# A change to a kernel

A Trainium2 kernel in Tile for eight cores. Each change is traced through the code before it is run; then its result is given, and at the end why.

## The inputs

From the reference program:

~~~python
kernel_name = 'mk_decoder_postln_d1_seqx_r8_0e14db'
~~~

The reference program's inputs, by name, type and shape, before any split over the cores:

~~~text
x: bfloat16 [32, 56, 128]
ctx_1024: bfloat16 [32, 1500, 128]
L0_attn_w_attn: bfloat16 [128, 384]
L0_attn_b_attn: bfloat16 [384]
L0_attn_w_proj: bfloat16 [128, 128]
L0_attn_b_proj: bfloat16 [128]
L0_xattn_wq: bfloat16 [128, 128]
L0_xattn_wk: bfloat16 [128, 128]
L0_xattn_wv: bfloat16 [128, 128]
L0_xattn_wo: bfloat16 [128, 128]
L0_xattn_rel_bias: bfloat16 [32, 16]
L0_ffn_w1_w: bfloat16 [512, 128]
L0_ffn_w1_s: bfloat16 [512]
L0_ffn_w2_w: bfloat16 [512, 128]
L0_ffn_w2_s: bfloat16 [512]
L0_ffn_h1_w: bfloat16 [512, 512]
L0_ffn_h1_s: bfloat16 [512]
L0_ffn_h2_w: bfloat16 [512, 512]
L0_ffn_h2_s: bfloat16 [512]
L0_ffn_w3_w: bfloat16 [128, 512]
L0_ffn_w3_s: bfloat16 [128]
~~~

## The kernel

This version passes the check below.

~~~python
import ml_dtypes
import numpy as np
import concourse.bass as bass
from concourse import mybir
BF = mybir.dt.bfloat16
F32 = mybir.dt.float32
I32 = mybir.dt.int32
ET = mybir.EngineType
ACTF = mybir.ActivationFunctionType
ALU = mybir.AluOpType
AX = mybir.AxisListType
NB, T, D, S, H = 4, 56, 128, 1500, 16
NT, P = 12, 125
EPS = 1e-5
CORES = ("core_a", "core_b", "hbm")
def input_shard_spec():
    spec = {
        "x": (CORES, None, None),
        "ctx_1024": (CORES, None, None),
    }
    for n in ("w1", "w2", "h1", "h2", "w3"):
        spec[f"L0_ffn_{n}_w"] = (CORES, None)
        spec[f"L0_ffn_{n}_s"] = (CORES,)
    return spec
def _bucket(rp):
    b = 16 if rp > 0 else 0
    a = abs(rp)
    if a < 8:
        return b + a
    return b + 7 + sum(a >= lim for lim in (8, 12, 16, 23, 32, 46, 64, 91))
def _consts():
    c = np.zeros((128, 362), np.float32)
    c[:, 0:128] = np.eye(128)
    for t in range(112):
        for s in range(112):
            if t // 56 != s // 56 or s > t:
                c[t, 128 + s] = -1e12
    for p in range(128):
        c[p, 240 + (p % 64) // 8] = 1.0
        c[p, 248 + (p // 8) % 2] = 1.0
    for k in range(56):
        c[k, 250 + 56 + k] = 1.0
    o = np.zeros((128, 308), np.float32)
    for i in range(4):
        for col in range(308):
            o[i * 32 + _bucket(col + 3 - i - 55), col] += 1.0
            o[i * 32 + 31, col] -= 1.0
    return c.astype(ml_dtypes.bfloat16), o.astype(ml_dtypes.bfloat16)
def kernel(tc, ins, outs):
    nc = tc.nc
    c1, c2 = _consts()
    cblob = nc.inline_tensor(c1, name="kconsts")
    oblob = nc.inline_tensor(c2, name="konehot")
    with (
        tc.sbuf_pool(name="cst", bufs=1) as cp,
        tc.sbuf_pool(name="wk", bufs=3) as wp,
        tc.manual_schedule(engines={ET.PE, ET.Activation, ET.DVE}),
    ):
        _body(tc, ins, outs, cp, wp, cblob, oblob)
def _body(tc, ins, outs, cp, wp, cblob, oblob):
    nc = tc.nc
    pe, act, dve, pool, sp = nc.tensor, nc.scalar, nc.vector, nc.gpsimd, nc.sync
    x, ctx = ins["x"], ins["ctx_1024"]
    out = outs[0]
    def sb(shape, name, dt=BF):
        return cp.tile(shape, dt, name=name)
    def load(eng, shape, src, name, dt=BF):
        t = cp.tile(shape, dt, name=name)
        eng.dma_start(out=t[:], in_=src)
        return t
    xn = load(sp, [112, 2, 128], x[:, :, :].rearrange("(j i) t c -> (i t) j c", j=2), "xn")
    cst = load(act, [128, 362], cblob[:, :], "cst")
    wat = load(sp, [128, 384], ins["L0_attn_w_attn"][:, :], "wat")
    batt = load(act, [128, 3], ins["L0_attn_b_attn"][:].rearrange("(k p) -> p k", p=128), "batt")
    wpj = load(sp, [128, 128], ins["L0_attn_w_proj"][:, :], "wpj")
    oneh = load(act, [128, 308], oblob[:, :], "oneh")
    act.preload_act_table_set("natural_log_exp_and_others")
    bprj = load(pool, [1, 128], ins["L0_attn_b_proj"][:].unsqueeze(0), "bprj")
    ident = cst[:, 0:128]
    id112 = cst[0:112, 0:112]
    mask = cst[0:112, 128:240]
    m8 = cst[:, 240:248]
    mpar = cst[:, 248:250]
    shid = cst[0:56, 250:362]
    ctxn = [sb([P, NT, 128], f"ctxn{b}") for b in range(NB)]
    ctxT = [sb([128, NT * P + 4], f"ctxT{b}") for b in range(NB)]
    kT = [sb([128, NT * P + 4], f"kT{b}") for b in range(NB)]
    vaug = [sb([128, NT, 8, 17], f"vaug{b}") for b in range(NB)]
    qbd = [sb([128, 8, 56], f"qbd{b}") for b in range(NB)]
    def load_ctx(b):
        sp.dma_start(out=ctxn[b][:, 0:2, :], in_=ctx[b, 0:250, :].rearrange("(j p) c -> p j c", p=P))
        sp.dma_start(out=ctxn[b][:, 2:12, :], in_=ctx[b, 250:1500, :].rearrange("(p j) c -> p j c", p=P))
    rel4 = sb([128, 64], "rel4")
    dve.memset(rel4[:], 0.0)
    load_ctx(0)
    wkx = load(sp, [128, 128], ins["L0_xattn_wk"][:, :], "wkx")
    wqx = load(sp, [128, 128], ins["L0_xattn_wq"][:, :], "wqx")
    for i in range(4):
        pool.dma_start(out=rel4[32 * i : 32 * i + 32, 16 * i : 16 * i + 16], in_=ins["L0_xattn_rel_bias"][:, :])
    load_ctx(1)
    wvx = load(sp, [128, 128], ins["L0_xattn_wv"][:, :], "wvx")
    won = load(sp, [128, 128], ins["L0_xattn_wo"][:, :], "won")
    w1n = load(sp, [64, 128], ins["L0_ffn_w1_w"][:, :], "w1n")
    w2n = load(sp, [64, 128], ins["L0_ffn_w2_w"][:, :], "w2n")
    h1n = load(sp, [64, 512], ins["L0_ffn_h1_w"][:, :], "h1n")
    h2n = load(sp, [64, 512], ins["L0_ffn_h2_w"][:, :], "h2n")
    w3n = load(sp, [16, 512], ins["L0_ffn_w3_w"][:, :], "w3n")
    load_ctx(2)
    load_ctx(3)
    scl = sb([64, 5], "scl")
    for k, nm in enumerate(("w1", "w2", "h1", "h2", "w3")):
        n = 16 if nm == "w3" else 64
        pool.dma_start(out=scl[0:n, k : k + 1], in_=ins[f"L0_ffn_{nm}_s"][:].unsqueeze(1))
    eps = sb([128, 1], "eps", F32)
    dve.memset(eps[:], EPS)
    ones1 = sb([1, 112], "ones1")
    dve.memset(ones1[:], 1.0)
    NW = 20
    wts = [sb([P, H, 64], f"wt{i}") for i in range(NW)]
    for b in range(NB):
        pool.memset(ctxT[b][:, NT * P :], 0.0)
        pool.memset(kT[b][:, NT * P :], 0.0)
    for b in range(NB):
        pool.memset(vaug[b][:, :, :, 16:17], 1.0)
    for i in range(NW):
        pool.memset(wts[i][:, :, 56:64], 1.0)
    sclf = sb([64, 5], "sclf", F32)
    pool.tensor_copy(sclf[:, 0:4], scl[:, 0:4])
    pool.tensor_copy(sclf[0:16, 4:5], scl[0:16, 4:5])
    for k, w in enumerate((w1n, w2n, h1n, h2n, w3n)):
        n = 16 if k == 4 else 64
        pool.tensor_scalar(w[:], w[:], sclf[0:n, k : k + 1], 1.0, ALU.mult, ALU.mult)
    wom = sb([128, 2, 128], "wom")
    mparf = sb([128, 2], "mparf", F32)
    pool.tensor_copy(mparf[:], mpar)
    for par in range(2):
        pool.tensor_scalar(wom[:, par, :], won[:], mparf[:, par : par + 1], 1.0, ALU.mult, ALU.mult)
    def wt(shape, name, dt=F32):
        return wp.tile(shape, dt, name=name, tag=name)
    def newton(var, n):
        v, y, a = wt([112, 1], "nv")[0:n], wt([112, 1], "ny")[0:n], wt([112, 1], "na")[0:n]
        dve.tensor_scalar(v, var, EPS, None, ALU.add)
        dve.tensor_scalar(y.bitcast(I32), v.bitcast(I32), -0.5, float(0x5F3759DF), ALU.mult, ALU.add)
        for _ in range(2):
            dve.tensor_tensor(a, y, y, ALU.mult)
            dve.scalar_tensor_tensor(a, a, -0.5, v, ALU.mult, ALU.mult)
            dve.scalar_tensor_tensor(y, a, 1.5, y, ALU.add, ALU.mult)
        return y
    def newton_pool(var, n, mean):
        v, y, a = wt([112, 1], "pv_")[0:n], wt([112, 1], "py_")[0:n], wt([112, 1], "pa_")[0:n]
        pool.tensor_scalar(v, var, EPS, 1.0, ALU.add, ALU.mult)
        pool.tensor_scalar(y.bitcast(I32), v.bitcast(I32), -0.5, float(0x5F3759DF), ALU.mult, ALU.add)
        for _ in range(2):
            pool.tensor_tensor(a, y, y, ALU.mult)
            pool.tensor_tensor(a, a, v, ALU.mult)
            pool.tensor_scalar(a, a, -0.5, 1.5, ALU.mult, ALU.add)
            pool.tensor_tensor(y, y, a, ALU.mult)
        return y
    def ln_act(var, n):
        r = wt([112, 1], "lr")[0:n]
        act.activation(r, var, ACTF.Ln, bias=eps[0:n, :])
        act.activation(r, r, ACTF.Exp, scale=-0.5)
        return r
    def stats(src, n):
        st, mv = wt([112, 6], "st"), wt([112, 2], "mv")
        dve.bn_stats(st[0:n], src)
        dve.bn_aggr(mv[0:n], st[0:n])
        return mv
    chp = tc.psum_pool(name="ch", bufs=4)
    flp = tc.psum_pool(name="fl", bufs=4)
    ch_pool, fl_pool = chp.__enter__(), flp.__enter__()
    def ch(shape, dt=F32):
        return ch_pool.tile(shape, dt, name="ch", tag="ch")
    def fl(shape, dt=F32):
        return fl_pool.tile(shape, dt, name="fl", tag="fl")
    x1 = sb([112, 2, 128], "x1")
    x1T = sb([128, 2, 112], "x1T")
    xT = sb([128, 2, 112], "xT")
    rsd = 1.0 / float(np.sqrt(np.float32(128)))
    battf = sb([128, 3], "battf", F32)
    xb = sb([112, 2, 128], "xb", F32)
    vp = sb([112, 2, 128], "vp")
    wvp = sb([128, 128], "wvp")
    wvT = sb([128, 128], "wvT")
    bvb = sb([128, 112], "bvb")
    eb = sb([P, 2, H, 56], "eb")
    qTs = [sb([128, 112], f"qTs{j}") for j in range(2)]
    kTs = [sb([128, 112], f"kTs{j}") for j in range(2)]
    def x_transpose(j):
        tp = ch([128, 112], BF)
        pe.transpose(tp[:], xn[:, j, :], id112)
        dve.tensor_copy(xT[:, j, :], tp[:])
    def attn_qk(j, on_act):
        qk = ch([128, 2, 112])
        for k in range(2):
            pe.matmul(qk[:, k, :], lhsT=wat[:, k * 128 : k * 128 + 128], rhs=xT[:, j, :], start=True, stop=True)
        if on_act:
            act.activation(kTs[j][:], qk[:, 1, :], ACTF.Identity, bias=battf[:, 1:2])
        dve.tensor_scalar(qTs[j][:], qk[:, 0, :], battf[:, 0:1], rsd, ALU.add, ALU.mult)
        if not on_act:
            dve.tensor_scalar(kTs[j][:], qk[:, 1, :], battf[:, 1:2], None, ALU.add)
    nm = [sb([112, 1], f"nm{j}", F32) for j in range(2)]
    sm = [sb([112, 1], f"sm{j}", F32) for j in range(2)]
    rs = [sb([112, 1], f"rs{j}", F32) for j in range(2)]
    pex = [sb([112, 112], f"pex{j}") for j in range(2)]
    yv = [sb([112, 128], f"yv{j}", F32) for j in range(2)]
    def attn_soft(j, mk):
        sps = mk([112, 112])
        pe.matmul(sps[:], lhsT=id112, rhs=mask, start=True, stop=False)
        pe.matmul(sps[:], lhsT=qTs[j][:], rhs=kTs[j][:], start=False, stop=True)
        dve.tensor_reduce(nm[j][:], sps[:], AX.X, ALU.max, negate=True)
        return sps
    def attn_exp(j, sps):
        act.activation(pex[j][:], sps[:], ACTF.Exp, bias=nm[j][:], accum_out=sm[j][:])
    def attn_pT(j, mk):
        tp = mk([112, 112], BF)
        pe.transpose(tp[:], pex[j][:], id112)
        dve.reciprocal(rs[j][:], sm[j][:])
        pT = sb([112, 112], f"pT{j}")
        dve.tensor_copy(pT[:], tp[:])
        return pT
    def attn_av(j, mk, pT):
        ps = mk([112, 128])
        pe.matmul(ps[:], lhsT=pT[:], rhs=vp[:, j, :], start=True, stop=True)
        dve.scalar_tensor_tensor(yv[j][:], ps[:], rs[j][:], xb[:, j, :], ALU.mult, ALU.add)
        return stats(yv[j][:], 112)
    def attn_x1(j, mk, mv, r):
        dve.tensor_scalar(x1[:, j, :], yv[j][:], mv[:, 0:1], r, ALU.subtract, ALU.mult)
        tp = mk([128, 112], BF)
        pe.transpose(tp[:], x1[:, j, :], id112)
        dve.tensor_copy(x1T[:, j, :], tp[:])
    def ctx_tr(mk, b, r):
        n = 8 if r == 0 else 4
        tp = mk([128, 8, 128], BF)
        for i in range(n):
            pe.transpose(tp[:, i, 0:P], ctxn[b][:, r * 8 + i, :], ident[0:P, 0:P])
        dve.tensor_copy(
            ctxT[b][:, r * 8 * P : (r * 8 + n) * P].rearrange("p (i s) -> p i s", s=P), tp[:, 0:n, 0:P]
        )
    def k_proj(mk, b, r, e):
        ps = mk([128, 512])
        pe.matmul(ps[:, 0:500], lhsT=wkx[:], rhs=ctxT[b][:, r * 500 : r * 500 + 500], start=True, stop=True)
        e(kT[b][:, r * 500 : r * 500 + 500], ps[:, 0:500])
    def v_proj(mk, b, r):
        ps = mk([128, 4, 128])
        for i in range(4):
            o = (r * 4 + i) * P
            pe.matmul(ps[:, i, :], lhsT=ctxT[b][:, o : o + 128], rhs=wvx[:], start=True, stop=True)
        dve.tensor_copy(vaug[b][:, r * 4 : r * 4 + 4, :, 0:16], ps[:].rearrange("p i (w e) -> p i w e", e=16))
    def q_proj(mk, b):
        ps = mk([128, 56])
        pe.matmul(ps[:], lhsT=wqx[:], rhs=x1T[:, b // 2, (b % 2) * 56 : (b % 2) * 56 + 56], start=True, stop=True)
        dve.tensor_tensor(
            qbd[b][:],
            ps[:].unsqueeze(1).to_broadcast([128, 8, 56]),
            m8.unsqueeze(2).to_broadcast([128, 8, 56]),
            ALU.mult,
        )
    def near_bias(j, g):
        bp = fl([128, 7, 64])
        for u in range(7):
            base = 52 - 4 * (g * 7 + u) + P * j
            pe.matmul(bp[:, u, :], lhsT=oneh[:, base : base + 128], rhs=rel4[:], start=True, stop=True)
        act.activation(
            eb[:, j, :, g * 28 : g * 28 + 28],
            bp[0:P].rearrange("p u (i h) -> p h (u i)", h=H),
            ACTF.Exp,
        )
    x_transpose(0)
    dve.tensor_copy(battf[:], batt[:])
    attn_qk(0, True)
    tp = fl([128, 128], BF)
    pe.transpose(tp[:], wat[:, 256:384], ident)
    act.copy(wvT[:], tp[:])
    sps = attn_soft(0, ch)
    dve.tensor_copy(bvb[:], batt[:, 2:3].to_broadcast([128, 112]))
    x_transpose(1)
    ps = fl([128, 128])
    pe.matmul(ps[:], lhsT=wvT[:], rhs=wpj[:], start=True, stop=True)
    act.copy(wvp[:], ps[:])
    attn_exp(0, sps)
    ps = fl([112, 2, 128])
    for j in range(2):
        pe.matmul(ps[:, j, :], lhsT=xT[:, j, :], rhs=wvp[:], start=True, stop=True)
    act.copy(vp[:], ps[:])
    pT = attn_pT(0, ch)
    xp = fl([112, 2, 128])
    for j in range(2):
        pe.matmul(xp[:, j, :], lhsT=id112, rhs=xn[:, j, :], start=True, stop=False)
        pe.matmul(xp[:, j, :], lhsT=bvb[:], rhs=wpj[:], start=False, stop=False)
        pe.matmul(xp[:, j, :], lhsT=ones1[:], rhs=bprj[:], start=False, stop=True)
    act.copy(xb[:], xp[:])
    mv = attn_av(0, ch, pT)
    near_bias(0, 0)
    r = ln_act(mv[:, 1:2], 112)
    act.preload_act_table_set("exp_and_others")
    ctx_tr(fl, 0, 0)
    ctx_tr(fl, 0, 1)
    k_proj(fl, 0, 0, act.copy)
    attn_x1(0, ch, mv, r)
    q_proj(ch, 0)
    k_proj(fl, 0, 1, act.copy)
    k_proj(fl, 0, 2, dve.tensor_copy)
    near_bias(0, 1)
    attn_qk(1, False)
    near_bias(1, 0)
    near_bias(1, 1)
    flp.__exit__(None, None, None)
    chp.__exit__(None, None, None)
    mspm = tc.psum_pool(name="ms", bufs=2, reuse_waits="tile")
    scpm = tc.psum_pool(name="sc", bufs=3, reuse_waits="tile")
    msp, scp = mspm.__enter__(), scpm.__enter__()
    def ms(shape, dt=F32):
        return msp.tile(shape, dt, name="ms", tag="ms")
    wmine = sb([128, 704], "wmine")
    wall = sb([128, 11, 8, 64], "wall")
    def ffn_weights():
        tp = ms([128, 704], BF)
        pe.transpose(tp[:, 0:64], w1n[:], ident[0:64, 0:64])
        pe.transpose(tp[:, 64:128], w2n[:], ident[0:64, 0:64])
        for q, w in enumerate((h1n, h2n)):
            for k in range(4):
                o = 128 + q * 256 + k * 64
                pe.transpose(tp[:, o : o + 64], w[:, k * 128 : k * 128 + 128], ident[0:64, 0:64])
        for k in range(4):
            o = 640 + k * 16
            pe.transpose(tp[:, o : o + 16], w3n[:, k * 128 : k * 128 + 128], ident[0:16, 0:16])
        dve.tensor_copy(wmine[:], tp[:])
        with tc.collective(replica_groups=[list(range(8))], shared_outs=[wall[:]], sems=1) as cc:
            cc.remote_dma_broadcast_einops(
                wall[:],
                wmine[:].rearrange("p (k f) -> p k f", f=64),
                remote_sem=cc.sems[0],
                repeat="R p k f -> S p k R f",
            )
            cc.wait_inc(cc.sems[0], 16, acquire=[wall[:]])
    def W12(k, m):
        return wall[:, k, 2 * m : 2 * m + 2, :].rearrange("p r f -> p (r f)")
    def HW(q, k, m):
        return wall[:, 2 + q * 4 + k, 2 * m : 2 * m + 2, :].rearrange("p r f -> p (r f)")
    def W3(k):
        return wall[:, 10, :, k * 16 : k * 16 + 16]
    aT = sb([128, 2, 2, 56], "aT")
    aTu = sb([128, 2, 2, 56], "aTu")
    x2U = [sb([112, 128], "x2U0"), sb([56, 128], "x2U1"), sb([56, 128], "x2U2")]
    x2T = [sb([128, 112], "x2T0"), sb([128, 56], "x2T1"), sb([128, 56], "x2T2")]
    recs = sb([128, NB, 8], "recs", F32)
    pvt = {}
    def fin_norm(b):
        o = pvt.pop(b)
        an = sb([128, 8, 16], f"an{b}")
        dve.reciprocal(recs[:, b, :], o[:, :, 16])
        dve.tensor_tensor(an[:], o[:, :, 0:16], recs[:, b, :].unsqueeze(2).to_broadcast([128, 8, 16]), ALU.mult)
        return an
    def fin_tr(b, mk, an):
        tp = mk([128, 2, 64], BF)
        pe.transpose(tp[:].rearrange("p q t -> p (q t)"), an[:].rearrange("p w d -> p (w d)"), ident)
        dst = aTu[:, :, b, :] if b < 2 else aT[:, b - 2, :, :]
        dve.tensor_copy(dst, tp[:, :, 0:56])
    def finish(b, mk):
        fin_tr(b, mk, fin_norm(b))
    def unit_mm(u, mk):
        n = 112 if u == 0 else 56
        y2 = mk([n, 128])
        pe.matmul(
            y2[:],
            lhsT=id112 if u == 0 else ident[0:112, 56 * (u - 1) : 56 * (u - 1) + 56],
            rhs=x1[:, 0 if u == 0 else 1, :],
            start=True,
            stop=False,
        )
        for par in range(2):
            lhsT = aTu[:, par].rearrange("p b t -> p (b t)") if u == 0 else aT[:, u - 1, par, :]
            pe.matmul(y2[:], lhsT=lhsT, rhs=wom[:, par, :], start=False, stop=(par == 1))
        return y2
    def unit_tr(u, mk):
        n = 112 if u == 0 else 56
        tp = mk([128, n], BF)
        pe.transpose(tp[:], x2U[u][:], ident[0:n, 0:n])
        dve.tensor_copy(x2T[u][:], tp[:])
    ustate = {}
    def unit_a(u):
        n = 112 if u == 0 else 56
        y2 = unit_mm(u, ms)
        y2s = sb([n, 128], f"y2s{u}", F32)
        dve.tensor_copy(y2s[:], y2[:])
        mv = stats(y2s[:], n)
        ustate[u] = (y2s, mv, newton_pool(mv[0:n, 1:2], n, None))
    def unit_b(u):
        n = 112 if u == 0 else 56
        y2s, mv, r = ustate[u]
        dve.tensor_scalar(x2U[u][:], y2s[:], mv[0:n, 0:1], r, ALU.subtract, ALU.mult)
        unit_tr(u, ms)
    hA1 = sb([128, 4, 112], "hA1")
    hp1 = sb([128, 4, 112], "hp1", F32)
    def early_w12(m):
        ps = ms([128, 2, 112])
        for k in range(2):
            pe.matmul(ps[:, k, :], lhsT=W12(k, m), rhs=x2T[0][:], start=True, stop=True)
        e = wt([128, 112], "e")
        act.activation(e[:], ps[:, 0, :], ACTF.Tanh, scale=0.5)
        dve.scalar_tensor_tensor(e[:], e[:], 1.0, ps[:, 0, :], ALU.add, ALU.mult)
        dve.scalar_tensor_tensor(hA1[:, m, :], e[:], 0.5, ps[:, 1, :], ALU.mult, ALU.mult)
    def early_h1(m2):
        ps = ms([128, 2, 112])
        for mm in range(2):
            for k in range(4):
                pe.matmul(ps[:, mm, :], lhsT=HW(0, k, m2 * 2 + mm), rhs=hA1[:, k, :], start=(k == 0), stop=(k == 3))
        dve.tensor_copy(hp1[:, 2 * m2 : 2 * m2 + 2, :], ps[:])
    def scores(g):
        b, i = divmod(g, NT)
        ps = scp.tile([128, 2, 512], F32, name="sc", tag="sc")
        for q in range(2):
            pe.matmul(
                ps[:, q, 0:448],
                lhsT=kT[b][64 * q : 64 * q + 64, i * P : i * P + 128],
                rhs=qbd[b][64 * q : 64 * q + 64].rearrange("p h t -> p (h t)"),
                start=True,
                stop=True,
            )
        w = wts[g % NW]
        act.activation(
            w[:, :, 0:56].rearrange("p (q h) t -> p q h t", q=2),
            ps[0:P, :, 0:448].rearrange("p q (h t) -> p q h t", t=56),
            ACTF.Exp,
        )
        if i < 2:
            dve.tensor_tensor(w[:, :, 0:56], w[:, :, 0:56], eb[:, i], ALU.mult)
    def pv(g):
        b, i = divmod(g, NT)
        if i == 0:
            pvt[b] = ms([128, 8, 17])
        w = wts[g % NW]
        for k in range(8):
            pe.matmul(
                pvt[b][:, k, :],
                lhsT=w[:, 2 * k : 2 * k + 2, :].rearrange("p h t -> p (h t)"),
                rhs=vaug[b][0:P, i, k, :],
                start=(i == 0 and k == 0),
                stop=(i == NT - 1),
                skip_group_check=True,
            )
    st = {}
    def X3():
        st["s"] = attn_soft(1, ms)
        attn_exp(1, st["s"])
    def X5():
        st["pT"] = attn_pT(1, ms)
    def X6():
        st["mv"] = attn_av(1, ms, st["pT"])
        st["r"] = newton_pool(st["mv"][:, 1:2], 112, None)
    def X7():
        attn_x1(1, ms, st["mv"], st["r"])
    def PVs(b, a, c):
        return [lambda g=b * NT + i: pv(g) for i in range(a, c)]
    def Tj(b):
        return [lambda r=r: ctx_tr(ms, b, r) for r in range(2)]
    def Kj(b):
        return [lambda r=r: k_proj(ms, b, r, dve.tensor_copy) for r in range(3)]
    def Vj(b):
        return [lambda r=r: v_proj(ms, b, r) for r in range(3)]
    Qj = [lambda b=b: q_proj(ms, b) for b in range(NB)]
    T1, T2, T3 = Tj(1), Tj(2), Tj(3)
    K1, K2, K3 = Kj(1), Kj(2), Kj(3)
    V0, V1, V2, V3 = Vj(0), Vj(1), Vj(2), Vj(3)
    plan = [
        [T1[0], T1[1]],
        [K1[0], Qj[1]],
        [K1[1], X3],
        [K1[2], X5],
        [X6, V0[0]],
        [V0[1], V0[2]],
        PVs(0, 0, 4) + [T2[0]],
        PVs(0, 4, 8) + [X7, T2[1]],
        PVs(0, 8, 12) + [K2[0], lambda: finish(0, ms)],
        [Qj[2], K2[1]],
        [K2[2], V1[0]],
        [V1[1], V1[2]],
        PVs(1, 0, 4) + [ffn_weights],
        PVs(1, 4, 8) + [T3[0], T3[1]],
        PVs(1, 8, 12) + [K3[0], lambda: finish(1, ms)],
        [Qj[3], K3[1], lambda: unit_a(0)],
        [K3[2], V2[0]],
        [V2[1], V2[2], lambda: unit_b(0)],
        PVs(2, 0, 4) + [lambda: early_w12(0)],
        PVs(2, 4, 8) + [lambda: early_w12(1), lambda: early_w12(2)],
        PVs(2, 8, 12) + [lambda: early_w12(3), lambda: finish(2, ms)],
        [V3[0], lambda: unit_a(1), V3[1], V3[2]] + PVs(3, 0, 4),
        PVs(3, 4, 8) + [lambda: early_h1(0), lambda: unit_b(1)],
        PVs(3, 8, 10) + [lambda: early_h1(1)],
    ]
    for k, jobs in enumerate(plan):
        scores(2 * k)
        scores(2 * k + 1)
        for f in jobs:
            f()
    act.preload_act_table_set("gelu_and_others")
    for f in PVs(3, 10, 12):
        f()
    an3 = fin_norm(3)
    scpm.__exit__(None, None, None)
    mspm.__exit__(None, None, None)
    tlp = tc.psum_pool(name="tl", bufs=8, reuse_waits="tile")
    tl_pool = tlp.__enter__()
    def tl(shape, dt=F32):
        return tl_pool.tile(shape, dt, name="tl", tag="tl")
    hB1 = sb([128, 4, 112], "hB1")
    hC = [sb([128, 4, 112], f"hC{j}") for j in range(2)]
    def w12(u):
        uv = [tl([128, 4, 56]) for _ in range(2)]
        for k in range(2):
            for m in range(4):
                pe.matmul(uv[k][:, m, :], lhsT=W12(k, m), rhs=x2T[u][:], start=True, stop=True)
        th = sb([128, 4, 56], f"th{u}", F32)
        act.activation(th[:], uv[0][:], ACTF.Tanh, scale=0.5)
        return uv, th
    def silu(u, uv, th):
        h = sb([128, 4, 56], f"hA_{u}")
        dve.scalar_tensor_tensor(th[:], th[:], 1.0, uv[0][:], ALU.add, ALU.mult)
        dve.scalar_tensor_tensor(h[:], th[:], 0.5, uv[1][:], ALU.mult, ALU.mult)
        return h
    def hid(q, src, n):
        ps = tl([128, 4, n])
        for m in range(4):
            for k in range(4):
                pe.matmul(ps[:, m, :], lhsT=HW(q, k, m), rhs=src[:, k, :], start=(k == 0), stop=(k == 3))
        return ps
    def w3_out(j):
        y3 = tl([112, 128])
        if j == 0:
            pe.matmul(y3[:], lhsT=id112, rhs=x2U[0][:], start=True, stop=False)
        else:
            pe.matmul(y3[:], lhsT=ident[0:56, 0:112], rhs=x2U[1][:], start=True, stop=False)
            pe.matmul(y3[:], lhsT=shid, rhs=x2U[2][:], start=False, stop=False)
        for k in range(4):
            pe.matmul(y3[:], lhsT=hC[j][:, k, :], rhs=W3(k), start=False, stop=(k == 3))
        return y3
    uv1, th1 = w12(1)
    act.activation(hB1[:], hp1[:], ACTF.Gelu)
    fin_tr(3, tl, an3)
    y2 = unit_mm(2, tl)
    hA_1 = silu(1, uv1, th1)
    mv2 = stats(y2[:], 56)
    r2 = newton(mv2[0:56, 1:2], 56)
    ps = hid(1, hB1, 112)
    act.activation(hC[0][:], ps[:], ACTF.Gelu)
    ps = hid(0, hA_1, 56)
    hB_1 = sb([128, 4, 56], "hB_1")
    act.activation(hB_1[:], ps[:], ACTF.Gelu)
    dve.tensor_scalar(x2U[2][:], y2[:], mv2[0:56, 0:1], r2, ALU.subtract, ALU.mult)
    unit_tr(2, tl)
    uv2, th2 = w12(2)
    y3 = w3_out(0)
    y3s = sb([112, 128], "y3s", F32)
    dve.tensor_copy(y3s[:], y3[:])
    mv3 = stats(y3s[:], 112)
    r3 = newton_pool(mv3[:, 1:2], 112, None)
    hA_2 = silu(2, uv2, th2)
    ps = hid(1, hB_1, 56)
    act.activation(hC[1][:, :, 0:56], ps[:], ACTF.Gelu)
    fin = [sb([112, 128], f"fin{j}") for j in range(2)]
    every = [sb([112, 8, 128], f"every{j}") for j in range(2)]
    outv = out[:, :, :].rearrange("(r j i) t c -> j (i t) r c", j=2, i=2)
    ps = hid(0, hA_2, 56)
    hB_2 = sb([128, 4, 56], "hB_2")
    act.activation(hB_2[:], ps[:], ACTF.Gelu)
    ps = hid(1, hB_2, 56)
    act.activation(hC[1][:, :, 56:112], ps[:], ACTF.Gelu)
    act.preload_act_table_set("natural_log_exp_and_others")
    with tc.collective(replica_groups=[list(range(8))], shared_outs=[e[:] for e in every], sems=2) as cc:
        dve.tensor_scalar(fin[0][:], y3s[:], mv3[:, 0:1], r3, ALU.subtract, ALU.mult)
        cc.remote_dma_broadcast_einops(every[0][:], fin[0][:], remote_sem=cc.sems[0], repeat="R p f -> S p R f")
        cc.wait_inc(cc.sems[0], 16, acquire=[every[0][:]])
        sp.dma_start(out=outv[0], in_=every[0][:])
        y3 = w3_out(1)
        mv = stats(y3[:], 112)
        r = ln_act(mv[:, 1:2], 112)
        dve.tensor_scalar(fin[1][:], y3[:], mv[:, 0:1], r, ALU.subtract, ALU.mult)
        cc.remote_dma_broadcast_einops(every[1][:], fin[1][:], remote_sem=cc.sems[1], repeat="R p f -> S p R f")
        cc.wait_inc(cc.sems[1], 16, acquire=[every[1][:]])
        sp.dma_start(out=outv[1], in_=every[1][:])
    tlp.__exit__(None, None, None)
~~~

## The check

Each version is built for the chip and then run in the instruction-level simulator with its race detector on. The run must end, and the outputs must be finite and agree with the reference within bounds. A version can fail by a data race, a semaphore race, a deadlock, NaN or inf, wrong values, a read of memory that it has not written, or a refusal by the build. The simulator fills memory that was never written with NaN and refuses most reads of bytes that still belong to an earlier tile. Tile gives a tile its slot at its first write; tiles of one tag take their slots in the order in which the code first writes them, while other ready work may be reordered; a deadlock over slots is found when the kernel is built.

## Change 1, to the kernel above

~~~diff
--- before.py
+++ after.py
@@ -36,7 +36,7 @@
             if t // 56 != s // 56 or s > t:
                 c[t, 128 + s] = -1e12
     for p in range(128):
-        c[p, 240 + (p % 64) // 8] = 1.0
+        c[p, 240 + (p % 32) // 8] = 1.0
         c[p, 248 + (p // 8) % 2] = 1.0
     for k in range(56):
         c[k, 250 + 56 + k] = 1.0
@@ -44,7 +44,6 @@
     for i in range(4):
         for col in range(308):
             o[i * 32 + _bucket(col + 3 - i - 55), col] += 1.0
-            o[i * 32 + 31, col] -= 1.0
     return c.astype(ml_dtypes.bfloat16), o.astype(ml_dtypes.bfloat16)
 def kernel(tc, ins, outs):
     nc = tc.nc
@@ -70,53 +69,60 @@
         return t
     xn = load(sp, [112, 2, 128], x[:, :, :].rearrange("(j i) t c -> (i t) j c", j=2), "xn")
     cst = load(act, [128, 362], cblob[:, :], "cst")
+    batt = load(pool, [128, 3], ins["L0_attn_b_attn"][:].rearrange("(k p) -> p k", p=128), "batt")
     wat = load(sp, [128, 384], ins["L0_attn_w_attn"][:, :], "wat")
-    batt = load(act, [128, 3], ins["L0_attn_b_attn"][:].rearrange("(k p) -> p k", p=128), "batt")
-    wpj = load(sp, [128, 128], ins["L0_attn_w_proj"][:, :], "wpj")
-    oneh = load(act, [128, 308], oblob[:, :], "oneh")
+    wpj = load(act, [128, 128], ins["L0_attn_w_proj"][:, :], "wpj")
     act.preload_act_table_set("natural_log_exp_and_others")
     bprj = load(pool, [1, 128], ins["L0_attn_b_proj"][:].unsqueeze(0), "bprj")
     ident = cst[:, 0:128]
     id112 = cst[0:112, 0:112]
     mask = cst[0:112, 128:240]
-    m8 = cst[:, 240:248]
+    m4 = cst[:, 240:244]
     mpar = cst[:, 248:250]
     shid = cst[0:56, 250:362]
     ctxn = [sb([P, NT, 128], f"ctxn{b}") for b in range(NB)]
     ctxT = [sb([128, NT * P + 4], f"ctxT{b}") for b in range(NB)]
     kT = [sb([128, NT * P + 4], f"kT{b}") for b in range(NB)]
     vaug = [sb([128, NT, 8, 17], f"vaug{b}") for b in range(NB)]
-    qbd = [sb([128, 8, 56], f"qbd{b}") for b in range(NB)]
+    qbd = [sb([128, 4, 56], f"qbd{b}") for b in range(NB)]
     def load_ctx(b):
         sp.dma_start(out=ctxn[b][:, 0:2, :], in_=ctx[b, 0:250, :].rearrange("(j p) c -> p j c", p=P))
         sp.dma_start(out=ctxn[b][:, 2:12, :], in_=ctx[b, 250:1500, :].rearrange("(p j) c -> p j c", p=P))
+    rel = sb([128, 2, 16], "rel")
+    relx = sb([128, 16], "relx")
     rel4 = sb([128, 64], "rel4")
-    dve.memset(rel4[:], 0.0)
+    rtab = ins["L0_xattn_rel_bias"]
     load_ctx(0)
     wkx = load(sp, [128, 128], ins["L0_xattn_wk"][:, :], "wkx")
     wqx = load(sp, [128, 128], ins["L0_xattn_wq"][:, :], "wqx")
     for i in range(4):
-        pool.dma_start(out=rel4[32 * i : 32 * i + 32, 16 * i : 16 * i + 16], in_=ins["L0_xattn_rel_bias"][:, :])
+        pool.dma_start(out=rel[32 * i : 32 * i + 32, 0, :], in_=rtab[:, :])
+    pool.dma_start(out=rel[:, 1, :], in_=rtab[31:32, :].to_broadcast([128, 16]))
     load_ctx(1)
     wvx = load(sp, [128, 128], ins["L0_xattn_wv"][:, :], "wvx")
-    won = load(sp, [128, 128], ins["L0_xattn_wo"][:, :], "won")
+    oneh = load(sp, [128, 308], oblob[:, :], "oneh")
     w1n = load(sp, [64, 128], ins["L0_ffn_w1_w"][:, :], "w1n")
     w2n = load(sp, [64, 128], ins["L0_ffn_w2_w"][:, :], "w2n")
     h1n = load(sp, [64, 512], ins["L0_ffn_h1_w"][:, :], "h1n")
     h2n = load(sp, [64, 512], ins["L0_ffn_h2_w"][:, :], "h2n")
     w3n = load(sp, [16, 512], ins["L0_ffn_w3_w"][:, :], "w3n")
     load_ctx(2)
+    won = load(sp, [128, 128], ins["L0_xattn_wo"][:, :], "won")
     load_ctx(3)
     scl = sb([64, 5], "scl")
     for k, nm in enumerate(("w1", "w2", "h1", "h2", "w3")):
         n = 16 if nm == "w3" else 64
         pool.dma_start(out=scl[0:n, k : k + 1], in_=ins[f"L0_ffn_{nm}_s"][:].unsqueeze(1))
     eps = sb([128, 1], "eps", F32)
+    warm = sb([128, 128], "warm")
+    dve.memset(warm[:], 0.0)
     dve.memset(eps[:], EPS)
     ones1 = sb([1, 112], "ones1")
     dve.memset(ones1[:], 1.0)
     NW = 20
     wts = [sb([P, H, 64], f"wt{i}") for i in range(NW)]
+    pool.memset(rel4[:], 0.0)
+    pool.tensor_tensor(rel[:, 0, :], rel[:, 0, :], rel[:, 1, :], ALU.subtract)
     for b in range(NB):
         pool.memset(ctxT[b][:, NT * P :], 0.0)
         pool.memset(kT[b][:, NT * P :], 0.0)
@@ -219,9 +225,11 @@
         pT = sb([112, 112], f"pT{j}")
         dve.tensor_copy(pT[:], tp[:])
         return pT
-    def attn_av(j, mk, pT):
+    def attn_av_mm(j, mk, pT):
         ps = mk([112, 128])
         pe.matmul(ps[:], lhsT=pT[:], rhs=vp[:, j, :], start=True, stop=True)
+        return ps
+    def attn_av_dve(j, ps):
         dve.scalar_tensor_tensor(yv[j][:], ps[:], rs[j][:], xb[:, j, :], ALU.mult, ALU.add)
         return stats(yv[j][:], 112)
     def attn_x1(j, mk, mv, r):
@@ -252,33 +260,38 @@
         pe.matmul(ps[:], lhsT=wqx[:], rhs=x1T[:, b // 2, (b % 2) * 56 : (b % 2) * 56 + 56], start=True, stop=True)
         dve.tensor_tensor(
             qbd[b][:],
-            ps[:].unsqueeze(1).to_broadcast([128, 8, 56]),
-            m8.unsqueeze(2).to_broadcast([128, 8, 56]),
+            ps[:].unsqueeze(1).to_broadcast([128, 4, 56]),
+            m4.unsqueeze(2).to_broadcast([128, 4, 56]),
             ALU.mult,
         )
-    def near_bias(j, g):
-        bp = fl([128, 7, 64])
+    def near_bias(mk, j, g):
+        bp = mk([128, 7, 64])
         for u in range(7):
             base = 52 - 4 * (g * 7 + u) + P * j
             pe.matmul(bp[:, u, :], lhsT=oneh[:, base : base + 128], rhs=rel4[:], start=True, stop=True)
-        act.activation(
+        dve.tensor_copy(
             eb[:, j, :, g * 28 : g * 28 + 28],
             bp[0:P].rearrange("p u (i h) -> p h (u i)", h=H),
-            ACTF.Exp,
         )
+    wps = fl([128, 128])
+    def warmup(n):
+        for _ in range(n):
+            pe.matmul(wps[:], lhsT=warm[:], rhs=warm[:], start=True, stop=True)
+    warmup(26)
     x_transpose(0)
     dve.tensor_copy(battf[:], batt[:])
     attn_qk(0, True)
+    x_transpose(1)
     tp = fl([128, 128], BF)
     pe.transpose(tp[:], wat[:, 256:384], ident)
     act.copy(wvT[:], tp[:])
     sps = attn_soft(0, ch)
+    attn_exp(0, sps)
     dve.tensor_copy(bvb[:], batt[:, 2:3].to_broadcast([128, 112]))
-    x_transpose(1)
     ps = fl([128, 128])
     pe.matmul(ps[:], lhsT=wvT[:], rhs=wpj[:], start=True, stop=True)
     act.copy(wvp[:], ps[:])
-    attn_exp(0, sps)
+    ctx_tr(fl, 0, 0)
     ps = fl([112, 2, 128])
     for j in range(2):
         pe.matmul(ps[:, j, :], lhsT=xT[:, j, :], rhs=wvp[:], start=True, stop=True)
@@ -290,21 +303,20 @@
         pe.matmul(xp[:, j, :], lhsT=bvb[:], rhs=wpj[:], start=False, stop=False)
         pe.matmul(xp[:, j, :], lhsT=ones1[:], rhs=bprj[:], start=False, stop=True)
     act.copy(xb[:], xp[:])
-    mv = attn_av(0, ch, pT)
-    near_bias(0, 0)
-    r = ln_act(mv[:, 1:2], 112)
-    act.preload_act_table_set("exp_and_others")
-    ctx_tr(fl, 0, 0)
+    ps_av = attn_av_mm(0, ch, pT)
     ctx_tr(fl, 0, 1)
     k_proj(fl, 0, 0, act.copy)
+    mv = attn_av_dve(0, ps_av)
+    r = ln_act(mv[:, 1:2], 112)
+    k_proj(fl, 0, 1, act.copy)
     attn_x1(0, ch, mv, r)
+    act.preload_act_table_set("exp_and_others")
+    act.activation(relx[:], rel[:, 0, :], ACTF.Exp)
+    for i in range(4):
+        pool.tensor_copy(rel4[32 * i : 32 * i + 32, 16 * i : 16 * i + 16], relx[32 * i : 32 * i + 32, :])
     q_proj(ch, 0)
-    k_proj(fl, 0, 1, act.copy)
+    attn_qk(1, False)
     k_proj(fl, 0, 2, dve.tensor_copy)
-    near_bias(0, 1)
-    attn_qk(1, False)
-    near_bias(1, 0)
-    near_bias(1, 1)
     flp.__exit__(None, None, None)
     chp.__exit__(None, None, None)
     mspm = tc.psum_pool(name="ms", bufs=2, reuse_waits="tile")
@@ -409,23 +421,26 @@
         dve.tensor_copy(hp1[:, 2 * m2 : 2 * m2 + 2, :], ps[:])
     def scores(g):
         b, i = divmod(g, NT)
-        ps = scp.tile([128, 2, 512], F32, name="sc", tag="sc")
-        for q in range(2):
+        ps = [scp.tile([128, 2, 512], F32, name="sc", tag="sc") for _ in range(2)]
+        for k, q in ((0, 0), (0, 2), (1, 1), (1, 3), (0, 1), (0, 3), (1, 0), (1, 2)):
+            o = (i + k) * P
+            c = (q % 2) * 224
             pe.matmul(
-                ps[:, q, 0:448],
-                lhsT=kT[b][64 * q : 64 * q + 64, i * P : i * P + 128],
-                rhs=qbd[b][64 * q : 64 * q + 64].rearrange("p h t -> p (h t)"),
+                ps[k][:, q // 2, c : c + 224],
+                lhsT=kT[b][32 * q : 32 * q + 32, o : o + 128],
+                rhs=qbd[b][32 * q : 32 * q + 32].rearrange("p h t -> p (h t)"),
                 start=True,
                 stop=True,
             )
-        w = wts[g % NW]
-        act.activation(
-            w[:, :, 0:56].rearrange("p (q h) t -> p q h t", q=2),
-            ps[0:P, :, 0:448].rearrange("p q (h t) -> p q h t", t=56),
-            ACTF.Exp,
-        )
-        if i < 2:
-            dve.tensor_tensor(w[:, :, 0:56], w[:, :, 0:56], eb[:, i], ALU.mult)
+        for k in range(2):
+            act.activation(
+                wts[(g + k) % NW][:, :, 0:56].rearrange("p (q h) t -> p q h t", q=2),
+                ps[k][0:P, :, 0:448].rearrange("p q (h t) -> p q h t", t=56),
+                ACTF.Exp,
+            )
+    def ebm(b, i):
+        w = wts[(b * NT + i) % NW]
+        pool.tensor_tensor(w[:, :, 0:56], w[:, :, 0:56], eb[:, i], ALU.mult)
     def pv(g):
         b, i = divmod(g, NT)
         if i == 0:
@@ -447,7 +462,7 @@
     def X5():
         st["pT"] = attn_pT(1, ms)
     def X6():
-        st["mv"] = attn_av(1, ms, st["pT"])
+        st["mv"] = attn_av_dve(1, attn_av_mm(1, ms, st["pT"]))
         st["r"] = newton_pool(st["mv"][:, 1:2], 112, None)
     def X7():
         attn_x1(1, ms, st["mv"], st["r"])
@@ -460,38 +475,41 @@
     def Vj(b):
         return [lambda r=r: v_proj(ms, b, r) for r in range(3)]
     Qj = [lambda b=b: q_proj(ms, b) for b in range(NB)]
+    EB = [[lambda b=b, i=i: ebm(b, i) for i in range(2)] for b in range(NB)]
+    FN = [lambda b=b: st.__setitem__(("an", b), fin_norm(b)) for b in range(NB)]
+    FT = [lambda b=b: fin_tr(b, ms, st[("an", b)]) for b in range(NB)]
+    NBJ = [lambda j=j, g=g: near_bias(ms, j, g) for j in range(2) for g in range(2)]
     T1, T2, T3 = Tj(1), Tj(2), Tj(3)
     K1, K2, K3 = Kj(1), Kj(2), Kj(3)
     V0, V1, V2, V3 = Vj(0), Vj(1), Vj(2), Vj(3)
     plan = [
-        [T1[0], T1[1]],
-        [K1[0], Qj[1]],
-        [K1[1], X3],
-        [K1[2], X5],
-        [X6, V0[0]],
+        [T1[0], T1[1], X3],
+        [K1[0], NBJ[0], X5],
+        [K1[1], NBJ[1], X6],
+        [K1[2], NBJ[2], Qj[1]],
+        [V0[0], NBJ[3], EB[0][0], EB[0][1], X7],
         [V0[1], V0[2]],
-        PVs(0, 0, 4) + [T2[0]],
-        PVs(0, 4, 8) + [X7, T2[1]],
-        PVs(0, 8, 12) + [K2[0], lambda: finish(0, ms)],
-        [Qj[2], K2[1]],
-        [K2[2], V1[0]],
-        [V1[1], V1[2]],
-        PVs(1, 0, 4) + [ffn_weights],
-        PVs(1, 4, 8) + [T3[0], T3[1]],
-        PVs(1, 8, 12) + [K3[0], lambda: finish(1, ms)],
-        [Qj[3], K3[1], lambda: unit_a(0)],
-        [K3[2], V2[0]],
-        [V2[1], V2[2], lambda: unit_b(0)],
-        PVs(2, 0, 4) + [lambda: early_w12(0)],
-        PVs(2, 4, 8) + [lambda: early_w12(1), lambda: early_w12(2)],
-        PVs(2, 8, 12) + [lambda: early_w12(3), lambda: finish(2, ms)],
-        [V3[0], lambda: unit_a(1), V3[1], V3[2]] + PVs(3, 0, 4),
-        PVs(3, 4, 8) + [lambda: early_h1(0), lambda: unit_b(1)],
-        PVs(3, 8, 10) + [lambda: early_h1(1)],
+        [T2[0]] + PVs(0, 0, 2) + [T2[1], ffn_weights],
+        [K2[0]] + PVs(0, 2, 5) + EB[1],
+        [K2[1]] + PVs(0, 5, 8) + [V1[0]],
+        [K2[2]] + PVs(0, 8, 12) + [V1[1]],
+        [FN[0], Qj[2], V1[2], FT[0]],
+        PVs(1, 0, 3) + [T3[0]],
+        [T3[1]] + PVs(1, 3, 6) + [K3[0]],
+        PVs(1, 6, 9) + EB[2] + [K3[1]],
+        PVs(1, 9, 12) + [K3[2]],
+        [FN[1], Qj[3], V2[0], FT[1]],
+        [V2[1], V2[2], lambda: unit_a(0)],
+        PVs(2, 0, 4) + [V3[0]],
+        PVs(2, 4, 8) + [lambda: unit_b(0)],
+        PVs(2, 8, 12) + [V3[1]] + EB[3],
+        [FN[2], V3[2], FT[2], lambda: early_w12(0)],
+        PVs(3, 0, 3) + [lambda: unit_a(1), lambda: early_w12(1), lambda: early_w12(2)],
+        PVs(3, 3, 6) + [lambda: early_w12(3), lambda: early_h1(0), lambda: unit_b(1)],
+        PVs(3, 6, 10) + [lambda: early_h1(1)],
     ]
     for k, jobs in enumerate(plan):
         scores(2 * k)
-        scores(2 * k + 1)
         for f in jobs:
             f()
     act.preload_act_table_set("gelu_and_others")
~~~

### Trace

1. Hunks in order.
- `_consts`: column 240+ becomes a one-hot over `(p % 32) // 8`; the `-1` on row 31 of `konehot` goes.
- Loads: `batt` moves to the pool queue, `wpj` to act, `oneh` to sp, and `won` moves later. `m8` becomes `m4` and `qbd` becomes [128,4,56]. New tiles are `rel` [128,2,16], `relx` [128,16] and `warm` [128,128]. `rel4` is zeroed by pool.
- `attn_av` splits into `_mm` and `_dve`. `near_bias` takes `mk` and copies instead of Exp.
- Prologue: 26 warm-up matmuls into an `fl` tile, and a new order of work.
- `scores(g)` takes two `sc` tiles and eight K=32 matmuls. `ebm` runs on pool.
- New plan, 24 entries, one `scores` call each.

2. Head layout. With d=8, partition p holds head p//8. Slice q covers p=32q..32q+31, so `(p % 32) // 8` picks heads 4q..4q+3. The output goes to `ps[k][:, q // 2, c : c + 224]`, c=(q%2)*224. q=0: bank 0, cols 0..223. q=1: bank 0, cols 224..447, heads 4..7. q=3: bank 1, cols 224..447, heads 12..15. The Exp reads `0:448` of both banks as (q=2, h=8), which gives heads 0..15 in order. `m4` is cols 240..243, and (p%32)//8 is at most 3. Shapes agree.

3. Coverage of g. `scores(2 * k)` for k=0..23 gives g=0,2,..,46. i is even and at most 10, so i+1 is at most 11 and stays in the batch. The last read is 11*125+128=1503, inside 1504, with the tail zeroed by `pool.memset(kT[b][:, NT * P :], 0.0)`.

4. Do the eight matmuls collide in PSUM? The order is (0,q0) bank A0, (0,q2) A1, (1,q1) B0, (1,q3) B1, (0,q1) A0, (0,q3) A1, (1,q0) B0, (1,q2) B1. A0 is written from row tile 0 and then row tile 1. Under the Trainium skill's PSUM page, different row tiles writing one bank at once collide, and Tile leaves two TensorE writes to queue order. (0,q1) needs row group 1, held by (1,q1), so it cannot run until that matmul has left the group. The skill's TensorE page states matmuls start and end in program order, so when (1,q1) has ended, (0,q0) has ended too. Likewise (1,q0) starts after (0,q1), which follows the end of (1,q1), the other writer of B0. For (0,q3) against (0,q2): (0,q3) follows (1,q3), which ends after (0,q2). For (1,q2): it follows (0,q3), which follows (1,q3). Each same-bank pair has a same-row-group matmul in between. Whether the race detector credits this chain is not printed.

5. Written bits. The second `start=True` in A0 clears bits, not data, and the first group is already complete with `stop=True`. Nothing accumulates there, so its values stand.

6. `sc` slots: 3 tiles of 2 banks, plus `ms` 2, make 8 banks. Pair n uses slots 0 and 1. Pair n+1 uses slot 2, then the slot freed by the Exp of pair n's first tile, which is ahead in ACT's order. Pair n+2 waits likewise on earlier Exps. No cycle.

7. `wts` has 20 slots. pv calls issued by the end of entries 6..23: 2,5,8,12,12,15,18,21,24,24,24,28,32,36,36,39,42,46. Entry k needs 2k-18 of them before it: k=10 needs 2 (12 done), k=16 needs 14 (24), k=23 needs 28 (42). The final `PVs(3, 10, 12)` completes 48.

8. Producers before consumers.
- b=1 scores start at k=6: K1 at 1,2,3, Qj[1] at 3.
- b=2 at k=12: K2 at 7,8,9, Qj[2] at 10, after X7 at 4.
- b=3 at k=18: K3 at 12,13,14, Qj[3] at 15.
- V0 at 4,5 before pv at 6; V1 at 8,9,10 before 11; V2 at 15,16 before 17; V3 at 17,19,20 before 21.
- T2 at 6 before K2; T3 at 11,12 before K3[0], which follows T3[1].
- EB[0] at 4 (g=0,1 scored at 0), EB[1] at 7 (scored at 6), EB[2] at 13 (12), EB[3] at 19 (18), each before its pv.

All `eb` parts are written by NBJ[3] in entry 4, ahead of EB[0].

9. `ms` has two slots. `pvt[0]` holds one from entry 6 to FN[0] at 10, and the remaining jobs take and release the other in turn. `pvt[1]` opens at 11, after FN[0]; the same holds at 17 after FN[1] and 21 after FN[2]. `near_bias` takes 7*64*4=1792 bytes, one bank. X3, X5 and X6 each release their tile through ACT or DVE work already queued behind its inputs.

10. Could the collective moved to entry 6 block pool ahead of `EB[0]`? The sent `wmine` depends on PE transposes behind pv(0) and pv(1), which depend on `EB[0]`. The send is therefore not ready before those multiplies, and the multiplies are traced first. Every core runs the same order. `wall` is first read by `early_w12(0)` at entry 20. The engine of `wait_inc` is not printed.

11. Bias. `rel[:, 0]` is four copies of the table, and `rel[:, 1]` is row 31 repeated; a DMA source may repeat. Pool subtracts, ACT writes all of `relx`, and pool copies diagonal blocks into zeroed `rel4`. Each `konehot` column has exactly one 1 per i block, so the matmul selects exp(rel-rel31) directly. Without the `-1` row the result equals the former exponential, apart from bf16 rounding of the difference. All operands are SBUF for pool. Highest base: 52+125+128=305, within 308.

12. Prologue. `warm` is zeroed by DVE before the warm-up matmuls, and `wps` is never read. Before `k_proj(fl, 0, 1, act.copy)`, ctxT[0] cols 0..999 come from `ctx_tr(fl, 0, 0)` and the rest from `(0,1)`. `attn_av_dve` reads `xb` and `rs[0]`, both written earlier in text. `attn_exp(0)` follows the max reduction. `ln_act` precedes the switch to `exp_and_others`. `ch` and `fl` are 8 banks, and each tile but `wps`, which is never read, is evacuated before four newer ones need its slot. `attn_qk(1, False)` runs before X3.

13. FFN chain. FT[0] at 10 and FT[1] at 15, then `unit_a(0)` at 16 and `unit_b(0)` at 18. FT[2] at 20 comes before `unit_a(1)` at 21. `early_w12(3)` precedes `early_h1(0)` in entry 22. `st` keys `("an", b)` are set by FN before FT reads them. SBUF change is under 1 KiB of additions, against `qbd` shrinking by 4*448 bytes.

14. Weighing. No certain fault appears. The riskiest access is the pair of row tiles sharing a PSUM bank; it is closed by the order tuple `((0, 0), (0, 2), (1, 1), (1, 3), (0, 1), ...)` together with in-order matmul completion. If a failure comes, a bank-conflict report there is the likeliest. The forecast is a pass.

Verdict before the run: it passes the check (chance of passing: 69 in 100).

### Result

The version failed with a data race.

~~~text
concourse.bass_interp.WorkerRaceCondition: Worker process crashed during simulation: 1 (exit code 1), 2 (exit code 1), 3 (exit code 1), 4 (exit code 1), 5 (exit code 1), 6 (exit code 1), 7 (exit code 1), 8 (exit code 1)
Worker 1 raised bass_rust.PsumBankConflict: PSUM bank conflict (core 0): PE WRITE(sc_422) and the earlier PE WRITE(sc_422) both use PSUM bank 2, partitions 0-31, and nothing orders them: the earlier instruction is PE instruction #128 and engine PE is only synchronized with PE instructions through #126. PSUM collision: two Tensor Engine matmuls from different row tiles (stationary operands at SBUF partitions 0 and 32, tiling mode 32x128) write the same PSUM bank quadrant (partitions 0-127 and 0-127) without ordering. The PE array runs different row tiles of one tiling mode concurrently; on trn2 [cut]
Prior Instruction I-424 :  PE Matmult wait:S[DVE_88]>=19 out=[dt.float32@sc_422_set:[[1024, 128], [1, 224]]] in=[dt.bfloat16@qbd0_131_set:[[224, 32], [1, 224]], dt.bfloat16@kT0_123_set:[[1504, 32], [1, 128]]] start_tensor_calc=True stop_tensor_calc=True tile_size=(32, 128) tile_position=(0, 0) ldweights=False  layer=timed_kernel
Current Instruction I-428 :  PE Matmult out=[dt.float32@sc_422_set+224:[[1024, 128], [1, 224]]] in=[dt.bfloat16@qbd0_131_set+7168:[[224, 32], [1, 224]], dt.bfloat16@kT0_123_set+48128:[[1504, 32], [1, 128]]] start_tensor_calc=True stop_tensor_calc=True tile_size=(32, 128) tile_position=(32, 0) ldweights=False  layer=timed_kernel
Prior Instruction Traceback:
File "kernel.py", line 58, in kernel
_body(tc, ins, outs, cp, wp, cblob, oblob)
File "kernel.py", line 512, in _body
scores(2 * k)
File "kernel.py", line 428, in scores
pe.matmul(
~~~

## Trying a fix

Both matmuls write `sc_422`, in bank 2. I-424 is `(0, 0)` at row tile (0, 0); I-428 is `(0, 1)` at (32, 0), output `+224`. The line `ps[k][:, q // 2, c : c + 224]` set this off: it pairs q=0 with 1 and q=2 with 3, so every sc bank has this clash. Step 4 names the pairing but clears it through `(1, 1)`. Queue order is not completion: the Trainium skill's TensorE page has the next matmul streaming while the previous one drains. The detector counts PE as synchronized only through #126, before #128. The message is cut after "on trn2". A repair must give each q its own bank. Four banks suffice when bank q holds both k halves; then each Exp covers eight heads of one k.

~~~diff
--- before.py
+++ after.py
@@ -425,7 +425,7 @@
         for k, q in ((0, 0), (0, 2), (1, 1), (1, 3), (0, 1), (0, 3), (1, 0), (1, 2)):
             o = (i + k) * P
-            c = (q % 2) * 224
+            c = k * 224
             pe.matmul(
-                ps[k][:, q // 2, c : c + 224],
+                ps[q // 2][:, q % 2, c : c + 224],
                 lhsT=kT[b][32 * q : 32 * q + 32, o : o + 128],
                 rhs=qbd[b][32 * q : 32 * q + 32].rearrange("p h t -> p (h t)"),
@@ -433,10 +433,11 @@
                 stop=True,
             )
-        for k in range(2):
-            act.activation(
-                wts[(g + k) % NW][:, :, 0:56].rearrange("p (q h) t -> p q h t", q=2),
-                ps[k][0:P, :, 0:448].rearrange("p q (h t) -> p q h t", t=56),
-                ACTF.Exp,
-            )
+        for half in range(2):
+            for k in range(2):
+                act.activation(
+                    wts[(g + k) % NW][:, 8 * half : 8 * half + 8, 0:56].rearrange("p (q h) t -> p q h t", q=2),
+                    ps[half][0:P, :, 224 * k : 224 * k + 224].rearrange("p q (h t) -> p q h t", t=56),
+                    ACTF.Exp,
+                )
     def ebm(b, i):
         w = wts[(b * NT + i) % NW]
~~~

Within one pair every bank now has a single row tile; a reused slot waits for both Exps of its earlier tile. The space stays at six sc banks plus two ms banks. The four Exps cover heads 0..7 and 8..15 for both chunks, and all follow the eight matmuls. The added ACT instructions bring no new slot cycle. A later fault in the new plan or the Pool bias path may still have been hidden, but a pass is likely. Chance of passing: 80 in 100.

The patched version passed the check.

The run confirms that with one q per bank the conflict is gone and that the values hold; the patched version was not run on a chip. The patch is a cure and keeps the change's 32-row slices. It gives up two larger Exps for four smaller ones, and the first now waits for both chunks' matmuls of its tile. "A repair must give each q its own bank" is too strong: a real wait would also serve.

## Why change 1 failed

The rule that decides stands in the message and on the PSUM page: different row tiles may not write one bank at the same time, and software must order them. Before the change, `ps[:, q, 0:448]` gave each 64-row tile its own bank. The hazard is real on trn2: that page reports error 1004 or wrong sums. This exact interleaving was not run on a chip, so whether it does harm there is not shown.

The trace in hindsight. Step 4 went wrong. It found the pair and the rule, then dismissed them with "has left the group" and "matmuls start and end in program order". In-order ends do not make a later matmul start after an earlier one has ended: the TensorE page has row tiles start about 4 ns apart, and has one matmul's drain overlap the next one's fill. An intermediate matmul in the same row group was assumed to act as a wait. The step also left the detector's treatment open, and step 14 still called the pair "closed".

Step 11 says "Highest base: 52+125+128=305"; the highest base is 177, and 305 is the slice end. In step 3 likewise, 1503 is the slice end and the last column read is 1502.

Step 10 left the engine of `wait_inc` open. By default it executes nothing and holds no engine; this core's later accesses to `wall` wait.

To carry over. When a matmul is split into smaller row tiles, list for each PSUM bank the start partitions of the stationary operands that write it; two different row tiles of one tiling mode that write the same quadrant of a bank need a real wait, an explicit drain or separate banks, and neither disjoint columns nor in-order completion replaces that.
